# A change to a kernel

A Trainium2 kernel in Tile. Each change is traced through the code before it is run; then its result is given, and at the end why.

## The reference

~~~python
import numpy as np
import jax
import jax.numpy as jnp
def _softmax(x, axis=-1):
    return jax.nn.softmax(x, axis=axis)
def _gelu(x):
    return jax.nn.gelu(x, approximate=True)
def _silu(x):
    return jax.nn.silu(x)
def _sigmoid(x):
    return jax.nn.sigmoid(x)
def _layernorm(x, axis=-1, eps=1e-05):
    m = jnp.mean(x, axis=axis, keepdims=True)
    v = jnp.var(x, axis=axis, keepdims=True)
    return (x - m) / jnp.sqrt(v + eps)
def _scatter_add(tgt, idx, src, axis=0):
    return tgt.at[idx].add(src)
def _segment_sum(src, seg, n):
    return jax.ops.segment_sum(src, seg, n)
kernel_name = 'mk_sandwich_d1_jaxref_r4_c14b80'
def setup_inputs(seed: int=0):
    np.random.seed(seed)
    _w = jnp.asarray
    def _L0_attn_setup():
        import jax, jax.numpy as jnp
        import numpy as np
        D_MODEL = 256
        N_HEADS = 16
        HEAD_DIM = D_MODEL // N_HEADS
        MAX_LEN = 512
        BATCH = 2
        SEQ = 512
        key = jax.random.key(seed)
        ks = jax.random.split(key, 10)
        s = 1.0 / np.sqrt(D_MODEL)
        inp = {'x': jax.random.normal(ks[0], (BATCH, SEQ, D_MODEL), dtype=jnp.float32), 'Wq': jax.random.uniform(ks[1], (D_MODEL, D_MODEL), jnp.float32, -s, s), 'bq': jax.random.uniform(ks[2], (D_MODEL,), jnp.float32, -s, s), 'Wk': jax.random.uniform(ks[3], (D_MODEL, D_MODEL), jnp.float32, -s, s), 'bk': jax.random.uniform(ks[4], (D_MODEL,), jnp.float32, -s, s), 'Wv': jax.random.uniform(ks[5], (D_MODEL, D_MODEL), jnp.float32, -s, s), 'bv': jax.random.uniform(ks[6], (D_MODEL,), jnp.float32, -s, s), 'Wo': jax.random.uniform(ks[7], (D_MODEL, D_MODEL), jnp.float32, -s, s), 'bo': jax.random.uniform(ks[8], (D_MODEL,), jnp.float32, -s, s), 'rel_emb': jax.random.normal(ks[9], (MAX_LEN * 2 - 1, HEAD_DIM), dtype=jnp.float32)}
        return inp
    _L0_attn_in = _L0_attn_setup()
    def _L0_ffn_setup():
        import jax, jax.numpy as jnp
        import numpy as np
        B, S, D = (8, 1024, 256)
        E, R, K = (6, 16, 2)
        key = jax.random.key(seed)
        ks = jax.random.split(key, 9)
        sc = 0.02
        return {'x': jax.random.normal(ks[0], (B, S, D), jnp.float32), 'base_W': jax.random.normal(ks[1], (D, D), jnp.float32) * sc, 'base_b': jax.random.normal(ks[2], (D,), jnp.float32) * sc, 'shared_A': jax.random.normal(ks[3], (R, D), jnp.float32) * sc, 'shared_B': jax.random.normal(ks[4], (D, R), jnp.float32) * sc, 'routed_A': jax.random.normal(ks[5], (E, R, D), jnp.float32) * sc, 'routed_B': jax.random.normal(ks[6], (E, D, R), jnp.float32) * sc, 'router_W': jax.random.normal(ks[7], (E, D), jnp.float32) * sc, 'router_b': jax.random.normal(ks[8], (E,), jnp.float32) * sc}
    _L0_ffn_in = _L0_ffn_setup()
    _d = {'L0_attn_x': _L0_attn_in['x'], 'L0_attn_Wq': _L0_attn_in['Wq'], 'L0_attn_bq': _L0_attn_in['bq'], 'L0_attn_Wk': _L0_attn_in['Wk'], 'L0_attn_bk': _L0_attn_in['bk'], 'L0_attn_Wv': _L0_attn_in['Wv'], 'L0_attn_bv': _L0_attn_in['bv'], 'L0_attn_Wo': _L0_attn_in['Wo'], 'L0_attn_bo': _L0_attn_in['bo'], 'L0_attn_rel_emb': _L0_attn_in['rel_emb'], 'L0_ffn_base_W': _L0_ffn_in['base_W'], 'L0_ffn_base_b': _L0_ffn_in['base_b'], 'L0_ffn_shared_A': _L0_ffn_in['shared_A'], 'L0_ffn_shared_B': _L0_ffn_in['shared_B'], 'L0_ffn_routed_A': _L0_ffn_in['routed_A'], 'L0_ffn_routed_B': _L0_ffn_in['routed_B'], 'L0_ffn_router_W': _L0_ffn_in['router_W'], 'L0_ffn_router_b': _L0_ffn_in['router_b']}
    _x0 = _d['L0_attn_x']
    _d['L0_attn_x'] = jax.random.normal(jax.random.fold_in(jax.random.key(seed), 1), (16, 1024, 256), dtype=_x0.dtype)
    del _x0
    return _d
def reference(L0_attn_x, L0_attn_Wq, L0_attn_bq, L0_attn_Wk, L0_attn_bk, L0_attn_Wv, L0_attn_bv, L0_attn_Wo, L0_attn_bo, L0_attn_rel_emb, L0_ffn_base_W, L0_ffn_base_b, L0_ffn_shared_A, L0_ffn_shared_B, L0_ffn_routed_A, L0_ffn_routed_B, L0_ffn_router_W, L0_ffn_router_b):
    def _L0_attn_ref(x, Wq, bq, Wk, bk, Wv, bv, Wo, bo, rel_emb):
        import jax, jax.numpy as jnp
        import numpy as np
        D_MODEL = 256
        N_HEADS = 16
        HEAD_DIM = D_MODEL // N_HEADS
        MAX_LEN = 512
        BATCH = 2
        SEQ = 512
        B, L, _ = x.shape
        def lin(x, W, b):
            return jnp.einsum('bld,ed->ble', x, W) + b
        def split_heads(t):
            return t.reshape(B, L, N_HEADS, HEAD_DIM).transpose(0, 2, 1, 3)
        q = split_heads(lin(x, Wq, bq))
        k = split_heads(lin(x, Wk, bk))
        v = split_heads(lin(x, Wv, bv))
        r = jnp.arange(L)
        idx = r[None, :] - r[:, None] + (MAX_LEN - 1)
        rel = rel_emb[idx]
        qk = jnp.einsum('bhld,bhrd->bhlr', q, k) / np.sqrt(HEAD_DIM)
        qk = qk + jnp.einsum('bhld,lrd->bhlr', q, rel)
        att = jax.nn.softmax(qk, axis=-1)
        out = jnp.einsum('bhlr,bhrd->bhld', att, v)
        out = out.transpose(0, 2, 1, 3).reshape(B, L, D_MODEL)
        return lin(out, Wo, bo)
    def _L0_ffn_ref(x, base_W, base_b, shared_A, shared_B, routed_A, routed_B, router_W, router_b):
        import jax, jax.numpy as jnp
        import numpy as np
        B, S, D = (8, 1024, 256)
        E, R, K = (6, 16, 2)
        base_out = jax.lax.stop_gradient(jnp.einsum('bsi,oi->bso', x, base_W) + base_b)
        shared_out = jnp.einsum('bsr,or->bso', jnp.einsum('bsi,ri->bsr', x, shared_A), shared_B)
        logits = jnp.einsum('bsi,ei->bse', x, router_W) + router_b
        gate = jax.nn.softmax(logits, axis=-1)
        topk_w, topk_i = jax.lax.top_k(gate, K)
        sparse_w = jnp.sum(jax.nn.one_hot(topk_i, E, dtype=gate.dtype) * topk_w[..., None], axis=-2)
        sparse_w = sparse_w / (jnp.sum(sparse_w, axis=-1, keepdims=True) + 1e-06)
        h = jnp.einsum('bsi,eri->bser', x, routed_A)
        routed_outs = jnp.einsum('bser,eor->bseo', h, routed_B)
        routed_out = jnp.einsum('bseo,bse->bso', routed_outs, sparse_w)
        return base_out + shared_out + routed_out
    x = L0_attn_x
    x = x + _layernorm(_L0_attn_ref(_layernorm(x, axis=-1), L0_attn_Wq, L0_attn_bq, L0_attn_Wk, L0_attn_bk, L0_attn_Wv, L0_attn_bv, L0_attn_Wo, L0_attn_bo, L0_attn_rel_emb), axis=-1)
    x = x + _layernorm(_L0_ffn_ref(_layernorm(x, axis=-1), L0_ffn_base_W, L0_ffn_base_b, L0_ffn_shared_A, L0_ffn_shared_B, L0_ffn_routed_A, L0_ffn_routed_B, L0_ffn_router_W, L0_ffn_router_b), axis=-1)
    return x
_drawn_inputs = setup_inputs
def setup_inputs(seed=0):
    import zlib
    import numpy as np
    out = dict(_drawn_inputs(seed))
    spreads = {}
    factors = {}
    for name, (base, spread) in spreads.items():
        noise = np.random.default_rng([zlib.crc32(name.encode()), seed]).standard_normal(out[name].shape)
        drawn = base * np.exp(spread * noise) if base else spread * noise
        out[name] = jnp.asarray(drawn.astype(out[name].dtype))
    for name, factor in factors.items():
        out[name] = (out[name] * factor).astype(out[name].dtype)
    return out
~~~

## The kernel

This version passes the check below. Lines that stand in the diff are not repeated here, as marked.

~~~python
import math
from contextlib import ExitStack
import concourse.bass as bass
import concourse.tile as tile
from concourse import bass_isa, mybir
from concourse.masks import make_identity
from concourse._compat import with_exitstack
F32 = mybir.dt.float32
F16 = mybir.dt.float16
I32 = mybir.dt.int32
AF = mybir.ActivationFunctionType
ALU = mybir.AluOpType
AX = mybir.AxisListType
PSUM = bass.MemoryType.PSUM
DRAM = bass.MemoryType.DRAM
P = 128
L = 1024
D = 256
H = 16
HD = 16
NJ = L // P
# ... lines 22 to 32 stand in the diff
    ctx: ExitStack,
    tc: tile.TileContext,
    x: bass.AP,
    wq: bass.AP,
    wk: bass.AP,
    wqT: bass.AP,
    wkT: bass.AP,
    wvT: bass.AP,
    woT: bass.AP,
    bq: bass.AP,
    bk: bass.AP,
    bv: bass.AP,
    bo: bass.AP,
    eT: bass.AP,
    elast: bass.AP,
    wcatT: bass.AP,
    bcat: bass.AP,
    base_b: bass.AP,
    router_b: bass.AP,
    out: bass.AP,
):
    nc = tc.nc
    NB = x.shape[0]
    cst = ctx.enter_context(tc.tile_pool(name="cst", bufs=1))
    dram = ctx.enter_context(tc.tile_pool(name="dram", bufs=1, space=DRAM))
    ident = cst.tile([P, P], F32, tag="ident", name="ident")
    make_identity(nc, ident)
# ... lines 60 to 72 stand in the diff
    wvs = cst.tile([P, 2, D], F32, tag="wvs", name="wvs")
    wos = cst.tile([P, 2, D], F32, tag="wos", name="wos")
    wcs = cst.tile([P, 2, WCAT], F32, tag="wcs", name="wcs")
    bcs = cst.tile([112, D], F32, tag="bcs", name="bcs")
    bvb = cst.tile([P, D], F32, tag="bvb", name="bvb")
    bob = cst.tile([P, D], F32, tag="bob", name="bob")
# ... lines 79 to 84 stand in the diff
        nc.vector.memset(gp[i][:], -1.0)
        nc.vector.memset(m2[i][:], -2.0)
# ... lines 87 to 94 stand in the diff
        nc.sync.dma_start(wn[:, 2:4, :], wk.rearrange("(c p) d -> p c d", p=P))
        with nc.allow_non_contiguous_dma("small vectors"):
# ... lines 97 to 105 stand in the diff
        nc.sync.dma_start(wcs[:], wcatT.rearrange("(c p) e -> p c e", p=P))
        nc.sync.dma_start(bcs[:], bcat)
        nc.sync.dma_start(bob[:], bcast(bo, D))
        nc.sync.dma_start(bbb[:], bcast(base_b, D))
        nc.sync.dma_start(rbb[:], bcast(router_b, 6))
        bnd = wp.tile([P, 8], F32, tag="bnd", name="bnd")
        nc.vector.tensor_reduce(bnd[:, 0:4], wn[:], AX.X, ALU.add, apply_absolute_value=True)
# ... lines 113 to 120 stand in the diff
        nc.vector.scalar_tensor_tensor(bm[:, 1:2], bm[:, 1:2], 0.25, bnd[:, 4:5], ALU.mult, ALU.add)
        bx = wp.tile([P, 2], F32, tag="bx", name="bx")
        nc.gpsimd.partition_all_reduce(bx[:], bm[:], P, bass_isa.ReduceOp.max)
        nc.vector.tensor_scalar_max(bx[:], bx[:], 2.0 ** -100)
        bi = wp.tile([P, 2], I32, tag="bi", name="bi")
        nc.vector.tensor_single_scalar(bi[:], bx[:].bitcast(I32), 23, ALU.logical_shift_right)
        si = wp.tile([P, 4], I32, tag="si", name="si")
        nc.vector.tensor_scalar(si[:, 0:2], bi[:], -1, 127 + EXP_TOP + 126, ALU.mult, ALU.add)
        nc.vector.tensor_scalar(si[:, 2:4], bi[:], -(EXP_TOP - 1), None, ALU.add)
        nc.vector.tensor_single_scalar(si[:], si[:], 23, ALU.logical_shift_left)
        sf = si[:].bitcast(F32)
        nc.vector.tensor_copy(sc[:, 0:2], sf[:, 0:2])
# ... lines 133 to 148 stand in the diff
    wp = ctx.enter_context(tc.tile_pool(name="wp", bufs=1))
    psd = ctx.enter_context(tc.tile_pool(name="psd", bufs=2, space=PSUM))
# ... lines 151 to 163 stand in the diff
        st = wp.tile([P, 6], F32, tag=tag + "st", name=tag + "st", bufs=2)
        mv = wp.tile([P, 2], F32, tag=tag + "mv", name=tag + "mv", bufs=2)
        rs = wp.tile([P, 1], F32, tag=tag + "rs", name=tag + "rs", bufs=2)
        nc.vector.bn_stats(st[:], src[:])
        nc.vector.bn_aggr(mv[:], st[:])
        nc.gpsimd.tensor_scalar(rs[:], mv[:, 1:2], EPS, None, ALU.add)
        nc.gpsimd.tensor_tensor(rs[:], rs[:], mhalf[:, 0:1], ALU.pow)
        return mv, rs
    def ln_apply(dst, src, st):
        mv, rs = st
        nc.vector.tensor_scalar(dst, src, mv[:, 0:1], rs[:], ALU.subtract, ALU.mult)
    def transposed(src, tag):
# ... lines 176 to 182 stand in the diff
        b, j = divmod(u, NJ)
        xt = wp.tile([P, D], F32, tag="xt", name="xt", bufs=2)
        nc.sync.dma_start(xt[:], x[b, j * P:(j + 1) * P, :])
# ... lines 186 to 192 stand in the diff
        yield
        pm = psm.tile([P, 512], F32, tag="pm", name="pq")
        for i, w in enumerate((wqs, wqs, wks, wks)):
            et = i % 2
# ... lines 197 to 213 stand in the diff
        vt = wp.tile([P, H, VW], F32, tag="vt", name="vt")
# ... lines 215 to 230 stand in the diff
        VT[b, c] = t
# ... lines 232 to 273 stand in the diff
                nc.vector.tensor_copy(dstv, srcv)
# ... lines 275 to 293 stand in the diff
        nc.vector.tensor_reduce(nm[:], pm[0:64, 0:P].rearrange("p (a j) -> p j a", j=32), AX.X, ALU.max,
# ... lines 295 to 303 stand in the diff
    def attend(u, c):
        T = TT.pop((u, c))
        v = VT[u // NJ, c]
# ... lines 307 to 314 stand in the diff
        avs = wp.tile([P, 512], F32, tag="avs", name="avs")
        nc.vector.tensor_copy(avs[:], av[:])
        yield
        pm = psm.tile([P, 512], F32, tag="pm", name="pf")
        for s in range(4):
            nc.tensor.transpose(pm[:, s * P:(s + 1) * P], avs[:, s * P:(s + 1) * P], ident[:])
# ... lines 321 to 338 stand in the diff
        ln_apply(y[:], y[:], st)
        x1 = wp.tile([P, D], F32, tag="x1", name="x1", bufs=2)
        nc.gpsimd.tensor_tensor(x1[:], xo[:], y[:], ALU.add)
# ... lines 342 to 348 stand in the diff
        yield
        pc = psc.tile([P, 512], F32, tag="pc", name="pc")
        for dc in range(2):
            nc.tensor.matmul(pc[:, 0:WCAT], gT[:, dc, :], wcs[:, dc, :], start=(dc == 0), stop=False,
                             skip_group_check=True)
        g = gp[u % 2]
        sm = wp.tile([P, 32], F32, tag="sm", name="sm")
        lg, ge, nmx, ssum = sm[:, 0:6], sm[:, 8:14], sm[:, 14:15], sm[:, 15:16]
        nc.vector.tensor_tensor(lg, pc[:, D + 112:WCAT], rbb[:], ALU.add)
        nc.vector.tensor_reduce(nmx, lg, AX.X, ALU.max, negate=True)
        nc.scalar.activation(ge, lg, AF.Exp, bias=nmx, accum_out=ssum)
        yield
        nc.vector.reciprocal(ssum, ssum)
        nc.vector.tensor_scalar(g[:, 0:6], ge, ssum, None, ALU.mult)
        m8, rp, w6 = sm[:, 16:24], sm[:, 24:32], sm[:, 0:6]
        nc.vector.max(m8, g[:])
        nc.vector.tensor_copy(m2[u % 2][:, 0:2], m8[:, 0:2])
        nc.vector.match_replace(rp, m2[u % 2][:], g[:], 0.0)
        nc.vector.tensor_tensor(w6, g[:, 0:6], rp[:, 0:6], ALU.subtract)
        nc.vector.tensor_reduce(ssum, w6, AX.X, ALU.add)
        nc.vector.tensor_scalar(ssum, ssum, 1e-6, None, ALU.add)
        nc.vector.reciprocal(ssum, ssum)
        hs = wp.tile([P, 7, 16], F32, tag="hs", name="hs")
        nc.scalar.copy(hs[:, 0, :], pc[:, D:D + 16])
        nc.vector.scalar_tensor_tensor(hs[:, 1:7, :], pc[:, D + 16:D + 112].rearrange("p (e r) -> p e r", r=16),
                                       ssum, w6.unsqueeze(2).to_broadcast([P, 6, 16]), ALU.mult, ALU.mult)
        yield
        pt = psm.tile([P, 512], F32, tag="pm", name="ph")
        nc.tensor.transpose(pt[0:112, 0:P], hs[:].rearrange("p e r -> p (e r)"), ident[:])
        hsT = wp.tile([112, P], F32, tag="hsT", name="hsT")
# ... lines 379 to 444 stand in the diff
        base_b=f("base_b"), router_b=f("router_b"),
    )
    return {k: np.ascontiguousarray(v) for k, v in d.items()}
def kernel(**inputs):
    import concourse.bacc as _bacc
    from concourse.bass_utils import run_bass_kernel_spmd as _run
    nc = _bacc.Bacc("TRN2", target_bir_lowering=False, num_devices=1)
    arrays, args = {}, []
    for name, a in layout(**inputs).items():
        arrays[f"in_{name}_dram"] = a
# ... lines 455 to 461 stand in the diff
~~~

## The check

Each version is built for the chip and then run in the instruction-level simulator with its race detector on. The run must end, and the outputs must be finite and agree with the reference within bounds. A version can fail by a data race, a semaphore race, a deadlock, NaN or inf, wrong values, a read of memory that it has not written, or a refusal by the build. The simulator fills memory that was never written with NaN and refuses most reads of bytes that still belong to an earlier tile. Tile gives a tile its slot at its first write; tiles of one tag take their slots in the order in which the code first writes them, while other ready work may be reordered; a deadlock over slots is found when the kernel is built.

## Change 1, to the kernel above

~~~diff
--- before.py
+++ after.py
@@ -22,11 +22,14 @@
 NC = L // P
 VW = HD + 1
 EXP_TOP = 14
-XW = 2047
+XW = 2048
+EW = XW + 8
 WCAT = 374
-TB = 14
+TB = 13
 LAG = 12
-DVE_EVAC = (3, 7)
+QOFF = 3
+DVE_EVAC = (1, 6)
+MANUAL = True
 EPS = 1e-5
 @with_exitstack
 def tile_attn_ffn(
@@ -60,13 +63,15 @@
     sc = cst.tile([P, 8], F32, tag="sc", name="sc")
     mhalf = cst.tile([P, 8], F32, tag="mhalf", name="mhalf")
     nc.gpsimd.memset(mhalf[:], -0.5)
-    etab = cst.tile([112, XW], F16, tag="etab", name="etab")
+    tabA = cst.tile([P, EW], F16, tag="tabA", name="tabA")
+    tabB = cst.tile([P, EW], F16, tag="tabB", name="tabB")
+    mk = cst.tile([P, 2], F16, tag="mk", name="mk")
     def bcast(ap1, n):
         return bass.AP(ap1.tensor, ap1.offset, [[0, P], [1, n]])
     qs, ks, vs = [], [], []
     for b in range(NB):
         qs.append(dram.tile([2, NJ, D, P], F16, tag=f"qs{b}", name=f"qs{b}"))
-        ks.append(dram.tile([2, NC, D, P], F16, tag=f"ks{b}", name=f"ks{b}"))
+        ks.append(dram.tile([2, NC + 3, D, P], F16, tag=f"ks{b}", name=f"ks{b}"))
         vs.append(dram.tile([L, H * VW], F32, tag=f"vs{b}", name=f"vs{b}"))
     wqs = cst.tile([P, 2, D], F32, tag="wqs", name="wqs")
     wks = cst.tile([P, 2, D], F32, tag="wks", name="wks")
@@ -79,6 +84,7 @@
     bbb = cst.tile([P, D], F32, tag="bbb", name="bbb")
     rbb = cst.tile([P, 6], F32, tag="rbb", name="rbb")
     bs = cst.tile([P, 6], F32, tag="bs", name="bs")
+    es = dram.tile([2, 16, XW], F16, tag="es", name="es")
     gp = [cst.tile([P, 8], F32, tag=f"gp{i}", name=f"gp{i}") for i in range(2)]
     m2 = [cst.tile([P, 8], F32, tag=f"m2{i}", name=f"m2{i}") for i in range(2)]
     for i in range(2):
@@ -87,8 +93,8 @@
     with tc.tile_pool(name="init", bufs=1) as wp:
         wn = wp.tile([P, 4, D], F32, tag="wn", name="wn")
         bqk = wp.tile([P, 6], F32, tag="bqk", name="bqk")
-        ef = wp.tile([112, XW], F32, tag="ef", name="ef")
-        nc.gpsimd.memset(ef[:], 0.0)
+        ef = wp.tile([P, XW // 8], F32, tag="ef", name="ef")
+        nc.sync.dma_start(ef[:], eT.rearrange("d (s y) -> (d s) y", s=8))
         nc.sync.dma_start(wqs[:], wqT.rearrange("(c p) e -> p c e", p=P))
         nc.sync.dma_start(wks[:], wkT.rearrange("(c p) e -> p c e", p=P))
         nc.sync.dma_start(wn[:, 0:2, :], wq.rearrange("(c p) d -> p c d", p=P))
@@ -97,9 +103,6 @@
             nc.sync.dma_start(bqk[:, 0:2], bq.rearrange("(c p) -> p c", p=P))
             nc.sync.dma_start(bqk[:, 2:4], bk.rearrange("(c p) -> p c", p=P))
             nc.sync.dma_start(bqk[:, 4:5], elast)
-        for g in range(3):
-            nc.sync.dma_start(ef[16 * g:16 * g + 16, :], eT)
-            nc.sync.dma_start(ef[64 + 16 * g:80 + 16 * g, 1:XW], eT[:, 0:XW - 1])
         nc.sync.dma_start(wvs[:], wvT.rearrange("(c p) e -> p c e", p=P))
         nc.sync.dma_start(bvb[:], bcast(bv, D))
         nc.sync.dma_start(wos[:], woT.rearrange("(c p) e -> p c e", p=P))
@@ -113,8 +116,7 @@
         ab = wp.tile([P, 4], F32, tag="ab", name="ab")
         nc.vector.tensor_reduce(ab[:], bqk[:, 0:4].unsqueeze(2), AX.X, ALU.add, apply_absolute_value=True)
         nc.vector.scalar_tensor_tensor(bnd[:, 0:4], bnd[:, 0:4], 16.0, ab[:], ALU.mult, ALU.add)
-        nc.vector.memset(bnd[:, 4:5], 0.0)
-        nc.vector.tensor_reduce(bnd[0:16, 4:5], ef[0:16, :], AX.X, ALU.max, apply_absolute_value=True)
+        nc.vector.tensor_reduce(bnd[:, 4:5], ef[:], AX.X, ALU.max, apply_absolute_value=True)
         bm = wp.tile([P, 2], F32, tag="bm", name="bm")
         nc.vector.tensor_tensor(bm[:, 0:1], bnd[:, 0:1], bnd[:, 1:2], ALU.max)
         nc.vector.tensor_tensor(bm[:, 1:2], bnd[:, 2:3], bnd[:, 3:4], ALU.max)
@@ -133,16 +135,28 @@
         nc.vector.tensor_tensor(sc[:, 2:3], sf[:, 2:3], sf[:, 3:4], ALU.mult)
         nc.vector.tensor_single_scalar(sc[:, 3:4], sc[:, 1:2], 0.25, ALU.mult)
         sq, sk, ds, sk4 = sc[:, 0:1], sc[:, 1:2], sc[:, 2:3], sc[:, 3:4]
+        nc.vector.tensor_scalar(ef[:], ef[:], sk, None, ALU.mult)
+        eh = wp.tile([P, 2, XW // 8], F16, tag="eh", name="eh")
+        nc.vector.tensor_copy(eh[:, 0, :], ef[:])
+        nc.vector.tensor_tensor(eh[:, 1, :], ef[:], eh[:, 0, :], ALU.subtract)
+        nc.sync.dma_start(es[:].rearrange("t d (s y) -> (d s) t y", s=8), eh[:])
+        nc.vector.memset(tabA[:, 0:8], 0.0)
+        nc.vector.memset(tabB[:, 0:8], 0.0)
+        for tab, rows in ((tabA, ((0, 1), (1, 1), (0, 1), (0, 2), (1, 2), (0, 2), (0, 0), (1, 0))),
+                          (tabB, ((0, 3), (1, 3), (0, 3), (0, 7), (1, 7), (0, 7), (0, 0), (0, 4)))):
+            for g, (hl, sh) in enumerate(rows):
+                nc.sync.dma_start(tab[16 * g:16 * g + 16, sh:sh + XW], es[hl])
+        nc.vector.tensor_scalar(wks[:], wks[:], sk4, None, ALU.mult)
         nc.vector.tensor_scalar(wqs[:], wqs[:], sq, None, ALU.mult)
-        nc.vector.tensor_scalar(wks[:], wks[:], sk4, None, ALU.mult)
         nc.vector.tensor_scalar(bs[:, 0:2], bqk[:, 0:2], sq, None, ALU.mult)
         nc.vector.tensor_scalar(bs[:, 2:4], bqk[:, 2:4], sk4, None, ALU.mult)
-        nc.vector.tensor_scalar(ef[:], ef[:], sk[:112], None, ALU.mult)
-        nc.scalar.copy(etab[:], ef[:])
-        elo = wp.tile([112, XW], F16, tag="elo", name="elo")
-        nc.vector.tensor_tensor(elo[:], ef[:], etab[:], ALU.subtract)
-        nc.sync.dma_start(etab[16:32, :], elo[16:32, :])
-        nc.sync.dma_start(etab[80:96, :], elo[80:96, :])
+        for i in (4, 5):
+            nc.vector.scalar_tensor_tensor(bs[:, i:i + 1], bqk[:, 4:5], sk, bs[:, i - 2:i - 1], ALU.mult, ALU.add)
+        mf = wp.tile([P, 4], F32, tag="mf", name="mf")
+        for i, (lo_, hi_) in enumerate(((0, 48), (96, 112), (48, 96), (112, 128))):
+            nc.vector.tensor_reduce(mf[:, i:i + 1], ident[:, lo_:hi_], AX.X, ALU.add)
+        for i in range(2):
+            nc.vector.tensor_tensor(mk[:, i:i + 1], mf[:, 2 * i:2 * i + 1], mf[:, 2 * i + 1:2 * i + 2], ALU.add)
     tp = ctx.enter_context(tc.tile_pool(name="tp", bufs=TB))
     kp = ctx.enter_context(tc.tile_pool(name="kp", bufs=8))
     qp = ctx.enter_context(tc.tile_pool(name="qp", bufs=1))
@@ -151,13 +165,15 @@
     psa = ctx.enter_context(tc.tile_pool(name="psa", bufs=1, space=PSUM))
     psm = ctx.enter_context(tc.tile_pool(name="psm", bufs=2, space=PSUM))
     psc = ctx.enter_context(tc.tile_pool(name="psc", bufs=1, space=PSUM))
-    qc = [qp.tile([112, 2, 8, P], F16, tag=f"qc{i}", name=f"qc{i}") for i in range(2)]
-    qz = [qp.tile([112, 64, 2, H], F16, tag=f"qz{i}", name=f"qz{i}") for i in range(2)]
+    qc = [qp.tile([96, 2, 8, P], F16, tag=f"qc{i}", name=f"qc{i}") for i in range(2)]
+    qa = [qp.tile([P, 32, 3, H], F16, tag=f"qa{i}", name=f"qa{i}") for i in range(2)]
+    qb = [qp.tile([P, 16, 4, H], F16, tag=f"qb{i}", name=f"qb{i}") for i in range(2)]
     av = psa.tile([P, 512], F32, tag="av", name="av")
     nc.vector.memset(av[:], 0.0)
     for i in range(2):
         nc.gpsimd.memset(qc[i][:], 0.0)
-        nc.gpsimd.memset(qz[i][:], 0.0)
+        nc.gpsimd.memset(qa[i][:], 0.0)
+        nc.gpsimd.memset(qb[i][:], 0.0)
     nms = dram.tile([NB * NJ, 2048], F32, tag="nms", name="nms")
     NU = NB * NJ
     def ln_stats(src, tag):
@@ -176,7 +192,7 @@
         pt = psm.tile([P, 512], F32, tag="pm", name="pt")
         for dc in range(2):
             nc.tensor.transpose(pt[:, dc * P:(dc + 1) * P], src[:, dc * P:(dc + 1) * P], ident[:])
-        dst = wp.tile([P, 2, P], F32, tag=tag, name=tag)
+        dst = wp.tile([P, 2, P], F32, tag="w", name=tag, bufs=6)
         nc.scalar.copy(dst[:].rearrange("p c k -> p (c k)"), pt[:, 0:2 * P])
         return dst
     def qkv(u):
@@ -186,7 +202,7 @@
         yield
         st = ln_stats(xt, "a")
         yield
-        ht = wp.tile([P, D], F32, tag="ht", name="ht")
+        ht = wp.tile([P, D], F32, tag="w", name="ht", bufs=6)
         ln_apply(ht[:], xt[:], st)
         yield
         hT = transposed(ht, "hT")
@@ -197,17 +213,21 @@
             for dc in range(2):
                 nc.tensor.matmul(pm[:, i * P:(i + 1) * P], w[:, dc, et * P:(et + 1) * P], hT[:, dc, :],
                                  start=(dc == 0), stop=(dc == 1))
-        hi = wp.tile([P, 4, P], F16, tag="hi", name="hi")
-        lo = wp.tile([P, 4, P], F16, tag="lo", name="lo")
-        for i in range(4):
-            cols = slice(i * P, (i + 1) * P)
+        n = 6 if j >= 5 else 4
+        hi = wp.tile([P, 6, P], F16, tag="hi", name="hi")
+        lo = wp.tile([P, 6, P], F16, tag="lo", name="lo")
+        for i in range(n):
+            cols = slice((i - i // 4 * 2) * P, (i - i // 4 * 2 + 1) * P)
             nc.scalar.activation(hi[:, i, :], pm[:, cols], AF.Identity, bias=bs[:, i:i + 1])
             nc.vector.scalar_tensor_tensor(lo[:, i, :], pm[:, cols], bs[:, i:i + 1], hi[:, i, :],
                                            ALU.add, ALU.subtract)
+        yield
         for hl, tl in ((0, hi), (1, lo)):
-            for i, dst in ((0, qs[b]), (2, ks[b])):
-                nc.sync.dma_start(dst[hl, j].rearrange("(c p) l -> p c l", p=P), tl[:, i:i + 2, :])
-        yield
+            for i, dst in ((0, qs[b][hl, j]), (2, ks[b][hl, j]), (4, ks[b][hl, j + 3] if j >= 5 else None)):
+                if dst is not None:
+                    dv = dst.rearrange("(d c h) l -> c h d l", d=HD, c=2)
+                    for cc in range(2):
+                        nc.sync.dma_start(dv[cc], tl[:, i + cc, :])
         pm = psm.tile([P, 512], F32, tag="pm", name="pv")
         for dc in range(2):
             nc.tensor.matmul(pm[:, 0:D], hT[:, dc, :], wvs[:, dc, :], start=(dc == 0), stop=(dc == 1))
@@ -215,16 +235,16 @@
         nc.gpsimd.memset(vt[:, :, HD:VW], 1.0)
         nc.vector.tensor_tensor(vt[:, :, 0:HD], pm[:, 0:D].rearrange("p (h d) -> p h d", d=HD),
                                 bvb[:].rearrange("p (h d) -> p h d", d=HD), ALU.add)
+        yield
         nc.sync.dma_start(vs[b][j * P:(j + 1) * P, :], vt[:].rearrange("p h w -> p (h w)"))
     KT, VT, TT, AC, MQ = {}, {}, {}, {}, {}
-    def load_k(b, c):
-        t = kp.tile([112, 8, P], F16, tag="k", name="k")
-        nc.gpsimd.memset(t[32:64, :, :], 0.0)
-        src = ks[b][:, c, :, :].rearrange("s (hp par d) r -> s par d hp r", par=2, d=HD)
+    def load_k(b, c, far=False):
+        t = kp.tile([96, 8, P], F16, tag="kf" if far else "k", name="k", bufs=2 if far else 8)
+        src = ks[b][:, c + 3 * far].rearrange("s (d par h) r -> s par d h r", par=2, d=HD)
         for par in range(2):
             for g, hl in ((0, 0), (1, 1), (2, 0)):
-                nc.sync.dma_start(t[64 * par + 16 * g:64 * par + 16 * g + 16, :, :], src[hl, par])
-        KT[b, c] = t
+                nc.sync.dma_start(t[48 * par + 16 * g:48 * par + 16 * g + 16, :, :], src[hl, par])
+        KT[b, c, far] = t
     def load_v(b, c):
         t = kp.tile([P, H * VW], F32, tag="v", name="v")
         nc.sync.dma_start(t[:], vs[b][c * P:(c + 1) * P, :])
@@ -232,42 +252,61 @@
     def load_q(u):
         b, j = divmod(u, NJ)
         i = u % 2
-        src = qs[b][:, j, :, :].rearrange("s (h d) l -> s d h l", d=HD)
-        srp = qs[b][:, j, :, :].rearrange("s (hp par d) l -> s par d hp l", par=2, d=HD)
+        src = qs[b][:, j].rearrange("s (d par h) l -> s par d h l", par=2, d=HD)
+        q1 = qp.tile([P, H, P], F16, tag="q1", name="q1")
+        for g, hl in enumerate((0, 0, 1, 0, 0, 1, 0, 0)):
+            nc.sync.dma_start(q1[16 * g:16 * g + 16, :, :], src[hl].rearrange("par d h l -> d par h l"))
         for par in range(2):
             for g, hl in ((0, 0), (1, 0), (2, 1)):
-                rows = slice(64 * par + 16 * g, 64 * par + 16 * g + 16)
-                nc.sync.dma_start(qc[i][rows, par, :, :], srp[hl, par])
-        q1 = qp.tile([112, H, P], F16, tag="q1", name="q1")
-        for par in range(2):
-            for g, hl in ((0, 0), (1, 0), (2, 1)):
-                rows = slice(64 * par + 16 * g, 64 * par + 16 * g + 16)
-                nc.sync.dma_start(q1[rows, :, :], src[hl])
-        for par in range(2):
-            rows = slice(64 * par, 64 * par + 48)
-            nc.gpsimd.tensor_copy(
-                qz[i][rows, :, par, :],
-                q1[rows].rearrange("p h (i two) -> p two i h", two=2)[:, par])
+                rows = slice(48 * par + 16 * g, 48 * par + 16 * g + 16)
+                nc.sync.dma_start(qc[i][rows, par, :, :], src[hl, par])
+        yield
+        m96 = mk[0:96].unsqueeze(1).unsqueeze(3)
+        for r in range(2):
+            nc.gpsimd.tensor_tensor(
+                qa[i][0:96, :, 1 + r, :], q1[0:96].rearrange("p h (x t) -> p t x h", t=4)[:, 1 + r],
+                mk[0:96, r:r + 1].unsqueeze(2).to_broadcast([96, 32, H]), ALU.mult)
+            yield
+        for r in range(2):
+            nc.gpsimd.tensor_tensor(
+                qb[i][0:96, :, 2 + r, :], q1[0:96].rearrange("p h (x t) -> p t x h", t=8)[:, 3 + 4 * r],
+                mk[0:96, r:r + 1].unsqueeze(2).to_broadcast([96, 16, H]), ALU.mult)
+        nc.gpsimd.tensor_copy(qa[i][96:P, :, 0, :], q1[96:P].rearrange("p h (x t) -> p t x h", t=4)[:, 0])
+        yield
+        for g in (6, 7):
+            nc.sync.dma_start(q1[16 * g:16 * g + 16, :, :], src[1].rearrange("par d h l -> d par h l"))
+        yield
+        for r in range(2):
+            nc.gpsimd.tensor_tensor(
+                qb[i][96:P, :, r, :], q1[96:P].rearrange("p h (x t) -> p t x h", t=8)[:, 4 * r],
+                mk[96:P, r:r + 1].unsqueeze(2).to_broadcast([32, 16, H]), ALU.mult)
     def fill(u, c):
         b, j = divmod(u, NJ)
         i = u % 2
         T = tp.tile([P, H, P], F32, tag="T", name="T")
-        k = KT[b, c]
+        far = c - j >= 5
+        k = KT[b, c, far]
         for hb in range(2):
             ps = psd.tile([P, 2, 512], F32, tag="ps", name="ps")
             for qq in range(2):
                 l32 = 2 * hb + qq
                 bank = ps[:, qq, :]
-                for ii in range(16):
-                    ip = 16 * l32 + ii
-                    x0 = P * c - P * j - 2 * ip + 1023
-                    nc.tensor.matmul(bank[:, ii * 32:(ii + 1) * 32], etab[:, x0:x0 + P],
-                                     qz[i][:, ip].rearrange("p a h -> p (a h)"),
-                                     start=(ii == 0), stop=False, skip_group_check=True)
-                bv_ = bank.rearrange("p (l hp a) -> p hp a l", l=32, a=2)
+                bl = bank.rearrange("p (l h) -> p l h", h=H)
+                for g in range(0 if far else 4):
+                    G = 4 * l32 + g
+                    x0 = P * c - P * j - 8 * G + 1023
+                    for a in range(2):
+                        nc.tensor.matmul(bl[:, 8 * g + 4 * a:8 * g + 4 * a + 3], tabA[:, x0 - 4 * a:x0 - 4 * a + P],
+                                         qa[i][:, 2 * G + a], start=(g == 0 and a == 0), stop=False,
+                                         skip_group_check=True)
+                    o = bl[:, 8 * g:8 * g + 8]
+                    o = bass.AP(o.tensor, o.offset, [o.ap[0], [3 * H, 2], [4 * H, 2], [1, H]])
+                    nc.tensor.matmul(o, tabB[:, x0:x0 + P], qb[i][:, G], start=False, stop=False,
+                                     skip_group_check=True)
+                bv_ = bank.rearrange("p (l a hp) -> p hp a l", l=32, a=2)
                 for hp in range(8):
                     nc.tensor.matmul(bv_[:, hp], k[:, hp, :], qc[i][:, :, hp, 32 * l32:32 * l32 + 32],
-                                     start=False, stop=(hp == 7), skip_group_check=True)
+                                     start=(far and hp == 0), stop=(hp == 7), skip_group_check=True)
             dstv = T[:, :, 64 * hb:64 * hb + 64].rearrange("p h l -> p l h")
             srcv = ps[:].rearrange("p q (l h) -> p (q l) h", h=H)
             if hb == 1 and c in DVE_EVAC:
@@ -275,19 +314,23 @@
             else:
                 nc.scalar.copy(dstv, srcv)
         TT[u, c] = T
-        tf = T[:].rearrange("p h l -> p (h l)")
+    def rowmax(u, c):
+        tf = TT[u, c][:].rearrange("p h l -> p (h l)")
         if c == 1:
             AC[u] = wp.tile([P, 2048], F32, tag="acc", name="acc")
             nc.vector.tensor_tensor(AC[u][:], TT[u, 0][:].rearrange("p h l -> p (h l)"), tf, ALU.max)
-        elif c > 1:
+        elif 1 < c < NC - 1:
             nc.vector.tensor_tensor(AC[u][:], AC[u][:], tf, ALU.max)
-        if c == NC - 1:
-            mq = wp.tile([P, 64], F32, tag="mq", name="mq")
-            nc.vector.tensor_reduce(mq[:], AC.pop(u)[:].rearrange("p (b k) -> p b k", k=32), AX.X, ALU.max,
-                                    apply_transpose=True)
-            MQ[u] = mq
+    def redmax(u, last):
+        mq = wp.tile([P, 64], F32, tag=f"mq{last}", name="mq")
+        src = TT[u, NC - 1][:].rearrange("p h l -> p (h l)") if last else AC.pop(u)[:]
+        nc.vector.tensor_reduce(mq[:], src.rearrange("p (b k) -> p b k", k=32), AX.X, ALU.max,
+                                apply_transpose=True)
+        MQ[u, last] = mq
+        if last:
+            nc.vector.tensor_tensor(mq[:], mq[:], MQ.pop((u, 0))[:], ALU.max)
     def chain(u):
-        mq = MQ.pop(u)
+        mq = MQ.pop((u, 1))
         pm = psm.tile([P, 512], F32, tag="pm", name="pm")
         nc.tensor.transpose(pm[0:64, 0:P], mq[:], ident[:])
         nm = wp.tile([64, 32], F32, tag="nm", name="nm")
@@ -295,9 +338,10 @@
                                 negate=True)
         row = nms[u, :]
         nc.sync.dma_start(row.rearrange("(b j) -> b j", j=32), nm[:])
+    def shift(u, c):
+        row = nms[u, :]
         src = bass.AP(row.tensor, row.offset, [[0, P], [1, 2048]])
-        for c in range(NC):
-            nc.gpsimd.dma_start(TT[u, c][:].rearrange("p h l -> p (h l)"), src, accum_op=ALU.add)
+        nc.gpsimd.dma_start(TT[u, c][:].rearrange("p h l -> p (h l)"), src, accum_op=ALU.add)
     def expo(u, c):
         tf = TT[u, c][:].rearrange("p h l -> p (h l)")
         nc.scalar.activation(tf, tf, AF.Exp, scale=ds)
@@ -307,8 +351,9 @@
         for s in range(4):
             for jj in range(4):
                 h = 4 * s + jj
+                hh = 8 * (h % 2) + h // 2
                 nc.tensor.matmul(av[32 * jj:32 * jj + VW, s * P:(s + 1) * P], v[:, h * VW:(h + 1) * VW],
-                                 T[:, h, :], start=(c == 0 and s == 0), stop=(c == NC - 1 and s == 3),
+                                 T[:, hh, :], start=(c == 0 and s == 0), stop=(c == NC - 1 and s == 3),
                                  skip_group_check=True)
     def post(u):
         b, j = divmod(u, NJ)
@@ -321,18 +366,18 @@
         pv = pm[:].rearrange("p (h w) -> p h w", w=32)
         rc = wp.tile([P, H], F32, tag="rc", name="rc")
         nc.vector.reciprocal(rc[:], pv[:, :, HD])
-        ot = wp.tile([P, D], F32, tag="ot", name="ot")
+        ot = wp.tile([P, D], F32, tag="w", name="ot", bufs=6)
         nc.vector.tensor_tensor(ot[:].rearrange("p (h d) -> p h d", d=HD), pv[:, :, 0:HD],
                                 rc[:].unsqueeze(2).to_broadcast([P, H, HD]), ALU.mult)
         yield
         oT = transposed(ot, "oT")
-        xo = wp.tile([P, D], F32, tag="xo", name="xo")
+        xo = wp.tile([P, D], F32, tag="w", name="xo", bufs=6)
         nc.sync.dma_start(xo[:], x[b, j * P:(j + 1) * P, :])
         yield
         pm = psm.tile([P, 512], F32, tag="pm", name="po")
         for dc in range(2):
             nc.tensor.matmul(pm[:, 0:D], oT[:, dc, :], wos[:, dc, :], start=(dc == 0), stop=(dc == 1))
-        y = wp.tile([P, D], F32, tag="y", name="y")
+        y = wp.tile([P, D], F32, tag="w", name="y", bufs=6)
         nc.vector.tensor_tensor(y[:], pm[:, 0:D], bob[:], ALU.add)
         st = ln_stats(y, "b")
         yield
@@ -342,7 +387,7 @@
         yield
         st = ln_stats(x1, "c")
         yield
-        h2 = wp.tile([P, D], F32, tag="h2", name="h2")
+        h2 = wp.tile([P, D], F32, tag="w", name="h2", bufs=6)
         ln_apply(h2[:], x1[:], st)
         yield
         gT = transposed(h2, "gT")
@@ -379,66 +424,93 @@
         nc.scalar.copy(hsT[:], pt[0:112, 0:P])
         yield
         nc.tensor.matmul(pc[:, 0:D], hsT[:], bcs[:], start=False, stop=True, skip_group_check=True)
-        y2 = wp.tile([P, D], F32, tag="y2", name="y2")
+        y2 = wp.tile([P, D], F32, tag="w", name="y2", bufs=6)
         nc.vector.tensor_tensor(y2[:], pc[:, 0:D], bbb[:], ALU.add)
         st = ln_stats(y2, "d")
         yield
         ln_apply(y2[:], y2[:], st)
         nc.gpsimd.tensor_tensor(y2[:], x1[:], y2[:], ALU.add)
+        yield
         nc.sync.dma_start(out[b, j * P:(j + 1) * P, :], y2[:])
-    first = [qkv(u) for u in range(NJ)]
-    for t in range(NJ + 6):
-        for u in range(NJ):
-            if u <= t:
-                next(first[u], None)
-    for c in range(NC):
-        load_k(0, c)
-    load_q(0)
+    NS = NU * NC
     live = []
-    NS = NU * NC
-    for s in range(NS + LAG + 2 * NC + 12):
-        if s < NS:
-            u, c = divmod(s, NC)
-            b, j = divmod(u, NJ)
-            fill(u, c)
-            if j == NJ - 1 and b + 1 < NB:
-                load_k(b + 1, c)
-            if c == 3 and u + 1 < NU:
-                load_q(u + 1)
-            if c == 0 and u + NJ < NU:
-                live.append(qkv(u + NJ))
-        if s >= NC and s % NC == 0 and s // NC <= NU:
-            chain(s // NC - 1)
-        if s >= LAG - 4:
-            u2, c2 = divmod(s - LAG + 4, NC)
-            if u2 < NU and u2 % NJ == 0:
-                load_v(u2 // NJ, c2)
+    def advance():
         for g in list(live):
-            try:
+            if next(g, live) is live:
+                live.remove(g)
+    def drive(g):
+        live.append(g)
+    with tc.manual_schedule() if MANUAL else ExitStack():
+        for t in range(NJ + 1):
+            if t < NJ:
+                drive(qkv(t))
+            advance()
+            if t == 6:
+                for _ in load_q(0):
+                    pass
+            if t >= 6:
+                load_k(0, t - 6)
+        for s in range(NS + LAG + 2 * NC + 12):
+            if LAG <= s < NS + LAG:
+                expo(*divmod(s - LAG, NC))
+            if s >= LAG + NC and (s - LAG) % NC == 0 and (s - LAG) // NC <= NU:
+                g = post((s - LAG) // NC - 1)
                 next(g)
-            except StopIteration:
-                live.remove(g)
-        if LAG < s <= NS + LAG:
-            u3, c3 = divmod(s - LAG - 1, NC)
-            attend(u3, c3)
-            if c3 == NC - 1:
-                g = post(u3)
-                next(g)
-                live.append(g)
-        if LAG <= s < NS + LAG:
-            expo(*divmod(s - LAG, NC))
+                drive(g)
+            if 1 <= s <= NS:
+                u, c = divmod(s - 1, NC)
+                rowmax(u, c)
+                if c == NC - 2:
+                    pass
+                if c == NC - 1:
+                    redmax(u, 1)
+            if s < NS:
+                u, c = divmod(s, NC)
+                fill(u, c)
+                if c == NC - 1:
+                    redmax(u, 0)
+            if s >= NC and s % NC == 0 and s // NC <= NU:
+                chain(s // NC - 1)
+            advance()
+            if LAG <= s < NS + LAG:
+                attend(*divmod(s - LAG, NC))
+            if s < NS:
+                b, j = divmod(u, NJ)
+                if c == 1 and u + 1 < NU:
+                    drive(load_q(u + 1))
+                if c == QOFF and u + NJ < NU:
+                    drive(qkv(u + NJ))
+                if b == 0 and j == 0 and c + 3 < NC:
+                    load_k(0, c + 3)
+                s1 = s + 4
+                u1, c1 = divmod(s1, NC)
+                if u1 < NU and c1 - u1 % NJ >= 5:
+                    load_k(u1 // NJ, c1, True)
+                if s >= 3:
+                    u1, c1 = divmod(s - 3, NC)
+                    if u1 % NJ == NJ - 1 and u1 + 1 < NU:
+                        load_k(u1 // NJ + 1, c1)
+            elif s == NS:
+                pass
+            if s >= LAG - 4:
+                u2, c2 = divmod(s - LAG + 4, NC)
+                if u2 < NU and u2 % NJ == 0:
+                    load_v(u2 // NJ, c2)
+            if NC + 1 <= s < NS + NC + 1:
+                shift(*divmod(s - NC - 1, NC))
 def layout(**i):
     import numpy as np
     a = {k: np.asarray(v) for k, v in i.items()}
     g = lambda n: a["L0_attn_" + n]
     f = lambda n: a["L0_ffn_" + n]
     r = g("rel_emb")
-    ext = np.concatenate([r[511:1023], r, np.repeat(r[1022:1023], 512, axis=0)], axis=0)
+    ext = np.concatenate([r[511:1023], r, np.repeat(r[1022:1023], 513, axis=0)], axis=0)
+    pe = np.arange(256).reshape(8, 2, 16).transpose(1, 0, 2).reshape(256)
     ra = f("routed_A").reshape(96, 256)
     rb = f("routed_B").transpose(0, 2, 1).reshape(96, 256)
     d = dict(
-        x=g("x"), wq=g("Wq"), wk=g("Wk"), wqT=g("Wq").T, wkT=g("Wk").T, wvT=g("Wv").T, woT=g("Wo").T,
-        bq=g("bq"), bk=g("bk"), bv=g("bv"), bo=g("bo"),
+        x=g("x"), wq=g("Wq")[pe], wk=g("Wk")[pe], wqT=g("Wq").T[:, pe], wkT=g("Wk").T[:, pe], wvT=g("Wv").T, woT=g("Wo").T,
+        bq=g("bq")[pe], bk=g("bk")[pe], bv=g("bv"), bo=g("bo"),
         eT=ext.T, elast=np.tile(r[1022], 8).reshape(128, 1),
         wcatT=np.concatenate([f("base_W"), f("shared_A"), ra, f("router_W")], axis=0).T,
         bcat=np.concatenate([f("shared_B").T, rb], axis=0),
@@ -455,7 +527,7 @@
         args.append(nc.dram_tensor(f"in_{name}_dram", a.shape, mybir.dt.from_np(a.dtype), kind="ExternalInput").ap())
     shape = arrays["in_x_dram"].shape
     args.append(nc.dram_tensor("out_0_dram", shape, F32, kind="ExternalOutput").ap())
-    with tile.TileContext(nc) as tc:
+    with tile.TileContext(nc, schedule_with_timeline_sim=True) as tc:
         tile_attn_ffn(tc, *args)
     r = _run(nc, [arrays], core_ids=[0])
     return r.results[0]["out_0_dram"]
~~~

### Trace

1. Hunks in order.
- Constants: `XW` 2048, `EW` 2056, `TB` 13, `MANUAL`.
- `tabA`/`tabB` [128,2056] fp16 and `mk` replace `etab`; `ks` gets 11 chunks; DRAM `es` is new.
- `ef` becomes [128,256]; the bound covers all partitions.
- Init: hi/lo table through `es`, shifted copies, `bs[:,4:6]`, masks.
- `qc` has 96 rows; `qa`/`qb` replace `qz`.
- Nine tiles move to tag `w`, `bufs=6`.
- `qkv`: `hi`/`lo` of 6, far keys, stores in (d c h) order, yields moved.
- `load_k`: tag `kf`, `bufs=2`. `load_q` becomes a generator.
- `fill`: new matmuls and start flags. `rowmax`, `redmax`, `shift` are split out; `attend` uses `hh`.
- New driver under `manual_schedule`; `layout` permutes by `pe`; new `TileContext` flag.

2. Are unwritten table columns read? `x0 = P*c - P*j - 8*G + 1023`. Lowest: c=0, j=7, G=15 gives 7, minus 4 gives 3. Highest non-far: c−j=4, G=0 gives columns 1535..1662. Columns 0:8 are memset and each group is written over `sh:sh+2048`, so 3..1662 is written on all 128 rows.

3. Relative term. Query l=8G+t needs e[x0+p−t], and a group with shift sh holds e[y−sh].
- `tabA` at `x0-4a`: rows 0:48 (shift 1) meet `qa` slot 1 under mask 0, giving t=4a+1. Rows 48:96 (shift 2) meet slot 2, giving t=4a+2. Table (hi,lo,hi) against `q1` (hi,hi,lo) gives three terms.
- Rows 96:128 (hi,lo at shift 0) meet slot 0 with q hi, t=4a. The q-lo term is still missing there.
- `tabB` rows 96:112 (shift 0) and 112:128 (shift 4) meet the reloaded lo rows under `mk`, which supplies it. Shifts 3 and 7 serve slots 2 and 3.
- The AP `[3H,2],[4H,2]` walks t=0,4,3,7, the slot order of `qb`.
The other blocks of `qa`/`qb` keep their memset zeros. All eight t are complete.

4. PSUM bits. Only g=0, a=0 has `start`. The Trainium skill's "PSUM — Partial Sum Buffer" states that this clears the bank's bits, and that later matmuls add where a bit is set and overwrite where it is clear, per column. So `tabB` adds at t=0,4 and overwrites at t=3,7, and the qk matmuls then add everywhere. For far chunks hp=0 starts and hp=1..7 overwrite disjoint columns. All 512 columns are written before evacuation.

5. Head order. `pe` makes feature = par·128+hp·16+d, so `dv[cc]` (h,d) matches partition hp·16+d. Bank column (a hp) equals the (par h) axis of `q1`. `hh = 8*(h%2)+h//2` maps h=3 to 9, which is par 1, hp 1. All 96 rows of `k` are loaded, so dropping its memset exposes nothing.

6. Far keys. c−j≥5 gives r−l ≥ 513, an index clamped to row 1022. `bs[:,4]` = elast·sk + `bs[:,2]`, and `cols` for i=4,5 are blocks 2,3. `ks[hl, j+3]` covers 8..10 of 11, and `c + 3*far` reads the same. Slots 4,5 of `hi`/`lo` are read only when j≥5.

7. Written before read? `qkv` stores q/k on its sixth `next`, at t=j+5 in the prologue, which is s=j−4.
- `load_k(0,t-6)` at t=6,7,8 follows stores at t=5,6,7; `load_k(0,c+3)` at s=c follows s=c−1.
- Far loads at s=1,2,3 read chunks 8,9,10, stored by `advance()` earlier in those same trips.
- Batch 1: `qkv(8+c)` stores at s=8c+9; `load_k(1,7)` is at s=66 after 65, and `fill(8,c)` is at 64+c.
- `load_q(u+1)` runs its six parts at c=2..7, ahead of the next `fill`.
No load is traced before its store.

8. Softmax chain. `rowmax(u,6)` and `redmax(u,0)` fall at s=8u+7 in that order; `redmax(u,1)` and `chain` at 8u+8; `shift(u,c)` at 8u+c+9; `expo` and `attend` at 8u+c+12. `post(u)` copies `av` at 8u+20, after `attend(u,7)` and ahead of `attend(u+1,0)`. The last `post` ends at NS+24, inside NS+40.

9. Slots.
- `T`: at `fill(s)`, tiles s−12..s are live, 13 = `TB`.
- `k`: reload at 59+c after last use at 56+c. `v`: reload at 72+c after 68+c.
- `w`: at s≡6 mod 8, `oT`, `xo`, `y`, the previous `y2` and `ht` make 5 of 6.
- `hi`, `lo`, `vt` (one slot): the older generator's store is traced before the newer write.

10. `kf` has 2 slots, and for j=0 three tiles are loaded at s=1,2,3 but first read at s=5,6,7. The third load needs the slot that `fill(0,5)` frees, later in the code. Is that a cycle? With each queue in written order, the sync queue stalls at s=3. `fill(0,4)` and `fill(0,5)` need `k`, `kf`, `qc` loaded earlier, and `ps` slots freed by ScalarE copies. Behind the stall stand the `vs` store of `qkv(7)`, the `xt` load of `qkv(8)`, whose first TensorE use is at s=7, and `load_k(0,7)`, whose tile is first read by `fill(3,7)`. At s=67 the same holds: `expo` at s=68,69 needs shifts from s=65,66, `attend(7,0)` uses an old `v`, and `post(6)` finds a `w` slot, with `y2` stored at s=64. That is a stall with no cycle.

11. SBUF bytes per partition: `T` 106496, `k` 16384, `kf` 4096, `v` 8704, `qp` 22528, `cst` 24352, `wp` 27200 (acc 8192, w 6144, hi/lo 3072, avs/xt/x1 6144, rest 3648). The total is 209760 against about 212992 usable by the Trainium skill's "SBUF — State Buffer", a margin of 3232. PSUM pools are unchanged.

12. Operands. GpSimd ops touch SBUF only and start at partition 0 or 96 on both inputs. fp16 offsets are element-aligned. No new DMA casts, since `eh`, `es` and the tables are all fp16. The `q1` and `dv[cc]` DMAs pair shapes of different rank with equal counts (16×2048, 128×128) and a contiguous last dimension.

13. Weighing. No fault is certain on the printed lines: indices, flags and trace order close. The risks left are a build deadlock on `kf` (step 10), then a refusal of a new access pattern or of space. The riskiest new access is `load_k(u1 // NJ, c1, True)` at s=3. It is closed by `fill(u, c)` standing before `advance()` at s=5 and needing nothing queued behind the stalled load. The forecast is a pass, with moderate confidence.

Verdict before the run: it passes the check (chance of passing: 55 in 100).

### Result

The version passed the check.

## Why change 1 passed

A near version produced NaN or inf:

~~~text
NonfiniteError: ks1_75 has 16384 nan elements, 100%
~~~

From that version to this one:

~~~diff
--- before.py
+++ after.py
@@ -487,6 +487,6 @@
                 if u1 < NU and c1 - u1 % NJ >= 5:
                     load_k(u1 // NJ, c1, True)
-                if s >= 1:
-                    u1, c1 = divmod(s - 1, NC)
+                if s >= 3:
+                    u1, c1 = divmod(s - 3, NC)
                     if u1 % NJ == NJ - 1 and u1 + 1 < NU:
                         load_k(u1 // NJ + 1, c1)
~~~

The place where the two versions part is the preload of the next batch's keys through DRAM, `load_k(u1 // NJ + 1, c1)`. The rule comes from the code: the load must be traced after the stores to `ks[b][hl, j]`. These stand after the fifth `yield` of `qkv`, so they come on the sixth `next`.

`qkv(8+c)` is driven at s=8c+3, after that trip's `advance()`, and stores at s=8c+9. Chunk 7 of batch 1 is stored at s=65.

With `divmod(s - 3, NC)` chunk c is loaded at s=59+c. Chunk 7 comes at s=66, after its store and ahead of `fill(11,7)` at s=95.

With `divmod(s - 1, NC)` the load falls at s=57+c, so chunk 7 is loaded at s=64, one trip before its store. Chunks 0 to 6 are stored by s=57 and are unaffected. Tile tracks dependencies in traced order, so nothing makes that load wait.

The message names `ks1_75` with 16384 NaN elements, 100%. That is the size of one `src[hl, par]`, 16×8×128, in batch 1. It does not name the chunk; by the count above, chunk 7 is the only one loaded before its store. On a chip the early load would likely read stale DRAM (not run).

The trace in hindsight. The forecast was right. Step 7 decided it: "`load_k(1,7)` is at s=66 after 65" is the margin the near version lost, though step 13 ranked `kf` as riskier.

Step 1 holds in "Nine tiles move to tag `w`": seven `tile()` lines change (`dst`, `ht`, `ot`, `xo`, `y`, `h2` and `y2`), and they make nine tiles, since `transposed` returns `hT`, `oT` and `gT`. 

The result settles the open doubts: no build deadlock on `kf` (step 10), no refusal for space (step 11) or for the new access patterns (step 12). Step 11 rested on an approximate figure for usable SBUF.

To carry over. When a hand-written driver loop stages data through a DRAM tile and generators delay the stores, count for the last chunk of each batch the trip on which the store is traced and the trip on which the load is traced. The store must come first.
